# A change to a kernel

A Trainium2 kernel in raw Bass for eight cores. Each change is traced through the code before it is run; then its result is given, and at the end why.

## The inputs

The reference program's inputs, by name, type and shape, before any split over the cores:

~~~text
x: float32 [1, 1024, 128]
ctx_1024: float32 [1, 6404, 128]
g_xattn: float32 [2]
g_ffn: float32 [2]
L0_xattn_Wq: float32 [128, 128]
L0_xattn_Wk: float32 [128, 128]
L0_xattn_Wv: float32 [128, 128]
L0_xattn_gru_wih: float32 [384, 128]
L0_xattn_gru_whh: float32 [384, 128]
L0_xattn_gru_bih: float32 [384]
L0_xattn_gru_bhh: float32 [384]
L0_xattn_slot_norm_w: float32 [128]
L0_xattn_input_norm_w: float32 [128]
L0_ffn_centroids: float32 [64, 128]
L0_ffn_expert_biases: float32 [64]
L0_ffn_Ws_up: float32 [128, 64]
L0_ffn_Ws_down: float32 [64, 128]
L0_ffn_W_up: float32 [64, 128, 64]
L0_ffn_W_down: float32 [64, 64, 128]
L1_xattn_Wq: float32 [128, 1024]
L1_xattn_Wkv: float32 [128, 2048]
L1_xattn_Wo: float32 [1024, 128]
L1_xattn_ln_g: float32 [128]
L1_xattn_ln_b: float32 [128]
L1_ffn_w_router: float32 [128, 8]
L1_ffn_w_gating: float32 [128, 8]
L1_ffn_w_gate: float32 [8, 128, 512]
L1_ffn_w_up: float32 [8, 128, 512]
L1_ffn_w_down: float32 [8, 512, 128]
~~~

## The kernel

This version passes the check below. Parts that the changes do not touch are left out, as marked.

~~~python
import math
import concourse.bass as bass
from concourse import mybir
from contextlib import ExitStack
FP32 = mybir.dt.float32
BF16 = mybir.dt.bfloat16
FP16 = mybir.dt.float16
ALU = mybir.AluOpType
ACT = mybir.ActivationFunctionType
AX = mybir.AxisListType
NCORES = 8
P = 128
D = 128
T = 1024
TT = T // P
TO = T // NCORES
M = 6404
FULL = M // P
TAIL = M - FULL * P
UT = -(-M // P)
# ... lines 21 to 23 left out
INNER = HEADS * DH
# ... lines 25 to 28 left out
VAL_SCALE = float(2 ** 20)
SLOT_EPS = 1e-6
# ... lines 31 to 33 left out
CPE = F1 // P
CH1 = E1 * CPE
assert TO == P and T == INNER and CPE == GT
C_WIN, C_WSLOT, C_BIR, C_BIZ, C_BIN, C_BHR, C_BHZ, C_BHN, C_LNG, C_LNB = range(10)
def top(ap):
    return ap.bitcast(BF16).rearrange("p (n b) -> p b n", b=2)[:, 1, :]
def half(h):
    return slice(512 * h, 512 * h + 512)
def tile(i):
    return slice(P * i, P * i + P)
def keep_awake(k, pe, bank, n):
    for _ in range(n):
        pe.matmul(k.ps[:, bank, :], k.zero_h[:, 0:P], k.zero_h[:, :], start=True, stop=True)
class Chain:
    def __init__(self, eng, sem, base=0):
        self.eng, self.sem, self.n = eng, sem, base
    def __call__(self, ins):
        self.n = self.n + 1
        ins.then_inc(self.sem, 1)
        self.eng.wait_ge(self.sem, self.n)
class Core:
# ... lines 55 to 58 left out
    def sem(self, name):
        return self.ctx.enter_context(self.nc.semaphore(name))
def build(nc, a, out):
    with ExitStack() as stack:
        k = Core(nc, stack)
        k.x = k.sb("x_rows", [P, TT, D])
        k.cols = k.sb("cols_sb", [P, 10])
# ... lines 66 to 77 left out
        k.zbias_neg = k.sb("gru_z_bias_less", [P, 1])
# ... lines 79 to 82 left out
        k.n_t = k.sb("ctx_ln_t", [P, UT, 2, P], FP16)
# ... lines 84 to 87 left out
        k.norm_sems = [k.sem(f"own_norm_{n}") for n in ("root", "row", "turned", "ready", "dve")]
        k.ps = stack.enter_context(nc.psum_tensor("ps", [P, 8, 512], FP32))
        k.ld_x, k.ld_small, k.ld_slot_w, k.ld_w0, k.ld_join = (k.sem(f"ld_{n}") for n in ("x", "small", "slot_w", "w0", "join"))
        with ExitStack() as l0:
            k.slots = k.sb("slots_t", [P, T], FP32, l0)
# ... lines 93 to 96 left out
            k.pth = k.sb("ctx_rms_t_hi", [P, UT * P], FP16, l0)
            k.ptl = k.sb("ctx_rms_t_lo", [P, UT * P], FP16, l0)
# ... lines 99 to 103 left out
            with ExitStack() as at:
                slot_attention(k, at, q)
        with ExitStack() as rest:
            k.w1 = k.sb("ffn1_w", [P, CH1, 3 * P], FP32, rest)
            k.ld_w1 = k.sem("ld_w1")
# ... lines 109 to 115 left out
R = 4
class SlotQueries:
    def __init__(self, k, scope):
        self.k = k
        self.qh, self.ql = (k.sb(n, [P, T], FP16, scope) for n in ("slot_qh", "slot_ql"))
        self.e = k.sb("slot_exps", [P, R, T], FP32, scope)
        self.el = k.sb("slot_exps_lo", [P, R, T], FP16, scope)
        self.t = [self.e[:, n, :] for n in range(R)] + [
            self.el[:, n:n + 2, :].rearrange("p a n -> p (a n)").bitcast(FP32) for n in range(0, R, 2)]
        self.slots_ready, self.sq, self.q_ps, self.ss, self.log, self.root, self.scaled, self.high, self.low = (
            k.sem(f"sq_{n}") for n in ("slots", "sq", "q_ps", "ss", "log", "root", "scaled", "high", "low"))
    def products(self, pe, it, h, q_bank):
        pe.wait_ge(self.slots_ready, 2 * it + h + 1)
        pe.matmul(self.k.ps[:, q_bank, :], self.k.wqk[:, :], self.k.slots[:, half(h)], start=True, stop=True).then_inc(self.q_ps, 1)
    def mean_squares(self, pe, it, h, ss_bank):
        pe.wait_ge(self.sq, 2 * it + h - 1)
        pe.matmul(self.k.ps[:, ss_bank, :], self.k.mean_w[:, :], self.t[0][:, half(h)], start=True, stop=True).then_inc(self.ss, 1)
    def square(self, act, it, h):
        act.wait_ge(self.slots_ready, 2 * it + h + 1)
        act.activation(self.t[0][:, half(h)], self.k.slots[:, half(h)], ACT.Square).then_inc(self.sq, 1)
    def roots(self, act, it, ss_banks):
# ... lines 137 to 143 stand in the diff
        n = 2 * it + h - 1
        dve.wait_ge(self.root, n)
        dve.wait_ge(self.q_ps, n)
        dve.scalar_tensor_tensor(out=self.t[3][:, half(h)], in0=self.k.ps[:, q_bank, :], scalar=self.k.win_s[:, :],
                                 in1=self.t[2][:, half(h)], op0=ALU.mult, op1=ALU.mult).then_inc(self.scaled, 1)
    def highs(self, act, it):
        for h in range(2):
            act.wait_ge(self.scaled, 2 * it + h - 1)
            act.activation(self.qh[:, half(h)], self.t[3][:, half(h)], ACT.Copy).then_inc(self.high, 1)
    def lows(self, dve, it):
        for h in range(2):
            dve.wait_ge(self.high, 2 * it + h - 1)
            dve.tensor_tensor(self.ql[:, half(h)], self.t[3][:, half(h)], self.qh[:, half(h)], ALU.subtract).then_inc(self.low, 1)
def prologue(k, scope, a, q):
    nc, ps = k.nc, k.ps
# ... lines 159 to 162 left out
    x_st = k.sb("n0_stats", [P, TT, 6], FP32, scope)
    x_mv = k.sb("n0_mv", [P, TT, 2], FP32, scope)
    x_sc = k.sb("n0_scale", [P, 2, TT], FP32, scope)
    x_rt = k.sb("n0_root", [P, 2, TT], FP32, scope)
    x_ms = k.sb("n0_mean_squares", [P, TT], FP32, scope)
    x_rs = k.sb("n0_rms_scale", [P, 3, TT], FP32, scope)
# ... lines 169 to 177 left out
    xr = free[:, 5 * INNER:5 * INNER + TT * D].rearrange("p (i d) -> p i d", d=D)
    wvo_sum = k.sb("wvo_sum", [P, D], FP32, scope)
    bias_b = wqv_t[:, 0:TO]
    k.ld_ctx = [k.sem(f"ld_ctx{c}") for c in range(len(CHUNKS))]
    consts, ident_ready, x_stats, x_aggr, x_root, x_scaled, x_ready, x_turned, ms_ready, xr_scaled, xr_ready, xr_turned, xr_copied, q_ps, q_high, d_ch, p_ch = (
        k.sem(n) for n in ("consts", "ident", "x_stats", "x_aggr", "x_root", "x_scaled", "x_ready", "x_turned", "ms_ready", "xr_scaled", "xr_ready", "xr_turned", "xr_copied",
                         "pro_q_ps", "pro_q_high", "pro_dve", "pro_pool"))
    w_turned, wt_ready, w_ps, w_copied = (k.sem(f"sw_{n}") for n in ("turned", "wt", "ps", "copied"))
    stats_done, aggr_done, mask_ready, msq_ready, roots_done, scaled, p_act, p_pool, p_turned, pth_done, ptl_done = (
        k.sem(f"c_{n}") for n in ("stats", "aggr", "mask", "msq", "roots", "scaled", "p_act", "p_pool", "turned", "pth", "ptl"))
    win_ready = k.sem("win_ready")
    vo_ps, vo_done, qk_ps, qk_done, sum_ps, sum_done, bias_ready = (
        k.sem(f"join_{n}") for n in ("vo_ps", "vo", "qk_ps", "qk", "sum_ps", "sum", "bias"))
    groups = [[(g, min(g + GT, hi)) for g in range(lo, hi, GT)] for lo, hi in CHUNKS]
    flat = [g for chunk in groups for g in chunk]
    first = [sum(len(g) for g in groups[:c]) for c in range(len(CHUNKS) + 1)]
    NB = 4
    X_BANK, WT_BANK, W_BANK, XR_BANK, Q_BANK, SUM_BANK = 4, 6, 7, 6, 4, 6
    JOIN = {"vo": (6, 6), "qk": (4, 4)}
    small = ((k.cols, "cols"), (k.gates, "gates"), (k.cent, "cent_t"), (k.bias_e, "bias_e"), (k.rout, "rout_w"))
    LASTC = len(CHUNKS) - 1
    def joined(which, r):
        return [(odd, slice(DH * odd, DH * odd + DH), JOIN[which][r] + odd) for odd in range(2)]
# ... lines 201 to 204 left out
    with nc.Block() as block:
        @block.sync
        def _(sp):
            sp.dma_start(k.x[:, :, :], a["x"].rearrange("(i p) d -> p i d", p=P)).then_inc(k.ld_x, 16)
            body = a["ctx"][0, 0:FULL * P, :].rearrange("(p j) d -> p j d", j=FULL)
            for c, (lo, hi) in enumerate(CHUNKS):
# ... lines 211 to 221 left out
        def _(pool):
# ... lines 223 to 230 left out
            for c, (lo, hi) in enumerate(CHUNKS):
# ... lines 232 to 235 left out
                if c == 0:
                    pool.wait_ge(xr_scaled, 1)
                    for i in range(TT):
                        pool.tensor_scalar(xr[:, i, :], k.x[:, i, :], x_rs[:, 1, i:i + 1], x_rs[:, 2, i:i + 1],
                                           ALU.mult, ALU.add).then_inc(xr_ready, 1)
        @block.vector
        def _(dve):
# ... lines 243 to 246 left out
            dve.memset(k.eps6[:, :], SLOT_EPS).then_inc(consts, 1)
# ... lines 248 to 265 left out
            def stats(c):
# ... lines 267 to 276 left out
                dve.scalar_tensor_tensor(out=msq[:, 0, lo:hi], in0=msq[:, 0, lo:hi], scalar=1e-6, in1=mv[:, lo:hi, 1],
                                         op0=ALU.add, op1=ALU.add).then_inc(msq_ready, 1)
                dve.memset(k.rows[:, lo:hi, D], VAL_SCALE)
            def scales(c):
# ... lines 281 to 286 left out
                dve.tensor_scalar(rms_v[:, lo:hi], recips[:, 0, lo:hi], VAL_SCALE, None, ALU.mult).then_inc(scaled, 1)
# ... lines 288 to 290 left out
                ins = dve.tensor_scalar(k.lnm[:, lo:hi], k.lnm[:, lo:hi], -1.0, 1.0, ALU.mult, ALU.add)
# ... lines 292 to 295 left out
            def lows(c):
                for n in range(first[c], first[c + 1]):
                    lo, hi = flat[n]
                    at = slice(lo * P, hi * P)
                    dve.wait_ge(pth_done, n + 1)
                    dve.scalar_tensor_tensor(out=k.ptl[:, at], in0=ps[:, n % NB, 0:(hi - lo) * P], scalar=1.0 / VAL_SCALE,
                                             in1=k.pth[:, at], op0=ALU.mult, op1=ALU.subtract).then_inc(ptl_done, 1)
# ... lines 303 to 311 left out
            dve.tensor_scalar(k.win_s[:, :], k.cols[:, C_WIN:C_WIN + 1], SLOT_SCALE, None, ALU.mult).then_inc(win_ready, 1)
# ... lines 313 to 321 left out
            for h in range(2):
                dve.wait_ge(q_high, h + 1)
                dve.scalar_tensor_tensor(out=q.ql[:, half(h)], in0=ps[:, Q_BANK + h, :], scalar=k.win_s[:, :],
                                         in1=q.qh[:, half(h)], op0=ALU.mult, op1=ALU.subtract).then_inc(q.low, 1)
# ... lines 326 to 328 left out
        def _(pe):
            def turn(c):
                for n in range(first[c], first[c + 1]):
# ... lines 332 to 338 left out
                    for j in range(lo, hi):
                        ins = pe.transpose(ps[:, n % NB, tile(j - lo)], k.rows[:, j, 0:D], k.ident[:, :])
                    ins.then_inc(p_turned, 1)
            def join(which, lhs, rhs, r, done):
                for s in range(INNER // P // 2):
                    c = r * (INNER // P // 2) + s
                    for odd, at, b in joined(which, r):
                        ins = pe.matmul(ps[:, b, tile(s)], lhs[at, c, :], rhs[at, c, :], start=True, stop=True)
                ins.then_inc(done, 1)
            pe.wait_ge(ident_ready, 1)
            for h in range(2):
                for i in range(4 * h, 4 * h + 4):
                    pe.wait_ge(x_ready, i + 1)
                    ins = pe.transpose(ps[:, X_BANK + h, tile(i - 4 * h)], xn[:, i, :], k.ident[:, :])
                ins.then_inc(x_turned, 1)
# ... lines 354 to 362 left out
            for h in range(2):
                for i in range(4 * h, 4 * h + 4):
                    pe.wait_ge(xr_ready, i + 1)
                    ins = pe.transpose(ps[:, XR_BANK + h, tile(i - 4 * h)], xr[:, i, :], k.ident[:, :])
                ins.then_inc(xr_turned, 1)
            turn(1)
            pe.wait_ge(q.slots_ready, 2)
            for h in range(2):
                pe.wait_ge(xr_copied, h + 1)
                pe.matmul(ps[:, Q_BANK + h, :], k.wqk[:, :], q.t[0][:, half(h)], start=True, stop=True).then_inc(q_ps, 1)
# ... lines 373 to 377 left out
            pe.wait_ge(q.low, 2)
# ... lines 379 to 381 left out
            for c in range(INNER // P):
                ins = pe.matmul(ps[:, SUM_BANK, 0:D], wv_t[:, c, :], wo[:, c, :], start=c == 0, stop=c == INNER // P - 1)
            ins.then_inc(sum_ps, 1)
# ... lines 385 to 390 left out
        def _(act):
            act.preload_act_table(ACT.Sqrt)
            act.wait_ge(consts, 1)
            act.wait_ge(x_aggr, TT)
            act.activation(x_rt[:, 0, :], x_mv[:, :, 1], ACT.Sqrt, bias=k.eps5[:, :]).then_inc(x_root, 1)
            act.wait_ge(x_scaled, 1)
            for i in range(TT):
                act.activation(xn[:, i, :], k.x[:, i, :], ACT.Identity, bias=x_sc[:, 1, i:i + 1],
                               scale=x_sc[:, 0, i:i + 1]).then_inc(x_ready, 1)
            act.wait_ge(ms_ready, 1)
            act.activation(x_rt[:, 1, :], x_ms[:, :], ACT.Sqrt, bias=k.eps6[:, :]).then_inc(x_root, 1)
# ... lines 402 to 405 left out
            def rows(c):
                lo, hi = CHUNKS[c]
                act.wait_ge(scaled, c + 1)
                for j in range(lo, hi):
                    if not on_pool(j):
                        act.activation(k.rows[:, j, 0:D], k.rows[:, j, 0:D], ACT.Copy, scale=rms_v[:, j:j + 1]).then_inc(p_act, 1)
            def highs(c):
                for n in range(first[c], first[c + 1]):
                    lo, hi = flat[n]
                    act.wait_ge(p_turned, n + 1)
                    act.activation(k.pth[:, lo * P:hi * P], ps[:, n % NB, 0:(hi - lo) * P], ACT.Copy,
                                   scale=1.0 / VAL_SCALE).then_inc(pth_done, 1)
            def copy_joined(which, m, r, done, copied, **scale):
                act.wait_ge(done, r + 1)
                for odd, _, b in joined(which, r):
                    act.activation(heads_of(m, r, odd), ps[:, b, :].rearrange("p (s d) -> p s d", d=D), ACT.Copy,
                                   **scale).then_inc(copied, 1)
# ... lines 423 to 427 left out
            for h in range(2):
                act.wait_ge(x_turned, h + 1)
                act.activation(k.slots[:, half(h)], ps[:, X_BANK + h, :], ACT.Copy).then_inc(q.slots_ready, 1)
# ... lines 431 to 434 left out
            act.activation(k.wqk[:, :], ps[:, W_BANK, 0:D], ACT.Copy, scale=k.cols[:, C_WSLOT:C_WSLOT + 1]).then_inc(w_copied, 1)
# ... lines 436 to 438 left out
            act.activation(k.wvi[:, :], ps[:, W_BANK, 0:3 * D], ACT.Copy, scale=k.cols[:, C_WIN:C_WIN + 1]).then_inc(w_copied, 1)
            highs(0)
            for h in range(2):
                act.wait_ge(xr_turned, h + 1)
                act.activation(q.t[0][:, half(h)], ps[:, XR_BANK + h, :], ACT.Copy).then_inc(xr_copied, 1)
# ... lines 444 to 447 left out
            for h in range(2):
                act.wait_ge(q_ps, h + 1)
                act.activation(q.qh[:, half(h)], ps[:, Q_BANK + h, :], ACT.Copy, scale=k.win_s[:, :]).then_inc(q_high, 1)
            copy_joined("vo", k.wvo, 0, vo_ps, vo_done, scale=k.cols[:, C_LNG:C_LNG + 1])
# ... lines 452 to 454 left out
            act.preload_act_table(ACT.Exp)
            copy_joined("vo", k.wvo, 1, vo_ps, vo_done, scale=k.cols[:, C_LNG:C_LNG + 1])
# ... lines 457 to 460 left out
            copy_sum(1, k.o_const)
def slot_attention(k, scope, sq):
    nc, ps, slots = k.nc, k.ps, k.slots
    wvi = k.wvi
    whh = [k.slot_w[:, D * (6 + n):D * (7 + n)] for n in range(3)]
    qh, ql, e, el, t, slots_ready = sq.qh, sq.ql, sq.e, sq.el, sq.t, sq.slots_ready
    LEAD = 3
    CUT, LAST_CUT = 192, 608
    def cut(j):
        return CUT if j < UT - 2 else LAST_CUT
    mx, nb, sums, rec = (k.sb(f"slot_{n}", [P, R, 1], FP32, scope) for n in ("mx", "nb", "sums", "rec"))
    vh, vl = (k.sb(n, [P, R, D + 1], FP16, scope) for n in ("slot_vh", "slot_vl"))
    v32 = k.sb("slot_v32", [P, D + 1], FP32, scope)
    den = k.sb("slot_den", [P, 2, TT], FP32, scope)
# ... lines 475 to 481 stand in the diff
    u_dve, u_act, ut_ps, ut_sb, r_ps, z_ps, n_ps, r_ready, z_ready, zh_ready, rh_ready, n_ready, g_dve, own_turned = (
# ... lines 483 to 489 stand in the diff
    LN_COUNT = (23, 23, UT - 46)
    LN_TILES = [{(8 if it == LAST else 2) * n: sum(LN_COUNT[:it]) + n for n in range(LN_COUNT[it])} for it in range(NITER)]
    def own_only(it):
        return it == LAST
    def tiles(it):
        return range(1 if own_only(it) else TT)
    def halves(it):
# ... lines 497 to 504 stand in the diff
        return (0, 2, 6) if own_only(it) else (0, 2)
    def pair(it, j):
        return score_banks(it)[j % len(score_banks(it))]
    def ln_tile(it, j):
        return LN_TILES[it].get(j)
    def ln_bank(it):
        return 5 if own_only(it) else 7
    with nc.Block() as block:
        @block.tensor
        def _(pe):
            for it in range(NITER):
                n0, own = it * UT, own_only(it)
                if it:
                    sq.products(pe, it, 0, 2)
                    for h in range(2):
                        sq.mean_squares(pe, it, h, h)
                    sq.products(pe, it, 1, 3)
                def scores(j):
# ... lines 523 to 536 stand in the diff
                        if i == 0:
                            pe.wait_ge(vh_ready, n0 + j + 1)
                        pe.matmul(acc[i], top(e[:, q, tile(i)]), vh[:, q, :], start=False, stop=False, skip_group_check=True)
                    for i in tiles(it):
                        if i == 0:
                            pe.wait_ge(vl_ready, n0 + j + 1)
                        pe.matmul(acc[i], top(e[:, q, tile(i)]), vl[:, q, :], start=False, stop=False, skip_group_check=True)
                    for i in tiles(it):
                        if i == 0 and own:
                            pe.wait_ge(el_dve if j % 2 else el_pool, j // 2 + 1)
                        elif i == 0:
                            pe.wait_ge(el_ready, n0 + j + 1)
                        ins = pe.matmul(acc[i], el[:, q, tile(i)], vh[:, q, :], start=False, stop=False, skip_group_check=True)
                    ins.then_inc(pv_done, 1)
                def turn_ln(n):
# ... lines 552 to 554 left out
                    if n >= 1:
                        pe.wait_ge(nt_done, n)
                    pe.matmul(ps[:, ln_bank(it), 0:P], k.n_rows[:, n, 0, :], k.ident_h[:, :], start=True, stop=True)
                    pe.matmul(ps[:, ln_bank(it), P:2 * P], k.n_rows[:, n, 1, :], k.ident_h[:, :], start=True, stop=True).then_inc(nt_ps, 1)
                for n in [i % (1 if own else 3) for i in range(AWAKE if it else 3)]:
                    pe.matmul(ps[:, ACC + n, :], k.zero_h[:, 0:P], k.zero_h[:, :], start=True, stop=False, skip_group_check=True)
                width = halves(it)[0].stop
                def gate(bank, n, h, of_slots, first, stop):
                    lhs, rhs = (whh[n], slots) if of_slots else (wvi[:, n * D:n * D + D], t[4])
                    return pe.matmul(ps[:, bank + h, 0:width], lhs, rhs[:, halves(it)[h]], start=first, stop=stop)
                def early_gates(j):
                    if j in GATES_BESIDE:
                        bank, n = GATES_BESIDE[j]
                        pe.wait_ge(exp_done, n0 + j + 1)
                        for h in range(len(halves(it))):
                            gate(bank, n, h, True, True, False)
                for j in range(LEAD):
                    scores(j)
                if own:
                    for j in range(UT + 1):
                        if j + LEAD < UT:
                            scores(j + LEAD)
                        if j >= 1:
                            early_gates(j - 1)
                            values(j - 1)
                        turn_ln(ln_tile(it, j - 3))
                        if j >= UT - AWAKE_LAST:
                            pe.wait_ge(nt_done, UT)
                            keep_awake(k, pe, ln_bank(it), 1 if j + LEAD < UT else 3 if j < UT else AWAKE_LAST)
# ... lines 584 to 611 stand in the diff
        def _(act):
# ... lines 613 to 619 stand in the diff
                    sq.highs(act, it)
                def turned_ln(n):
                    if n is None:
                        return
                    act.wait_ge(nt_ps, n + 1)
                    act.activation(k.n_t[:, n, :, :], ps[:, ln_bank(it), 0:2 * P].rearrange("p (a n) -> p a n", a=2),
                                   ACT.Copy).then_inc(nt_done, 1)
                def ln_high(n):
                    if n is not None:
                        act.activation(k.n_rows[:, n, 0, :], k.rows[:, n, 0:D], ACT.Identity, bias=k.lnm[:, n:n + 1],
                                       scale=k.lnr[:, n:n + 1]).then_inc(nh_ready, 1)
                def exps(j):
                    b = pair(it, j)
                    act.wait_ge(nb_ready, n0 + j + 1)
                    if j >= R:
                        act.wait_ge(pv_done, n0 + j - R + 1)
                    act.activation(e[:, j % R, :].rearrange("p (h n) -> p h n", h=2), ps[:, b:b + 2, :],
                                   ACT.Exp, bias=nb[:, j % R, :], accum_out=sums[:, j % R, :]).then_inc(exp_done, 1)
                def rows_high(j):
                    act.wait_ge(rec_ready, n0 + j + 1)
                    act.activation(vh[:, j % R, :], k.rows[:, j, :], ACT.Copy, scale=rec[:, j % R, :]).then_inc(vh_ready, 1)
                if own:
# ... lines 642 to 644 left out
                        if j >= 1:
                            rows_high(j - 1)
                        turned_ln(ln_tile(it, j - 6))
                        ln_high(ln_tile(it, j))
                else:
                    for j in range(UT):
                        exps(j)
                        rows_high(j)
                        turned_ln(ln_tile(it, j - 4))
                        ln_high(ln_tile(it, j))
                act.preload_act_table(ACT.Sigmoid)
                if it == 0:
                    act.activation(k.tg[:, :], k.gates[:, :], ACT.Tanh)
                r, z, hn_r, n_t, u_t, z_not = t
                g0, width = gates_before(it), halves(it)[0].stop
# ... lines 660 to 670 stand in the diff
                    act.activation(u_t[:, at], ps[:, GN + h, 0:width], ACT.Copy).then_inc(ut_sb, 1)
                for h, at in enumerate(halves(it)):
                    act.wait_ge(r_ps, g0 + h + 1)
                    act.activation(r[:, at], ps[:, GR + h, 0:width], ACT.Sigmoid, bias=k.bsum[:, 0:1]).then_inc(r_ready, 1)
                    if h:
# ... lines 676 to 682 stand in the diff
        def _(pool):
            for it in range(NITER):
                n0, own = it * UT, own_only(it)
                def ln_low(n):
                    if n is None:
                        return
                    if n >= 1:
                        pool.wait_ge(nl_ready, n)
                    pool.tensor_scalar(n32[:, :], k.rows[:, n, 0:D], k.lnr[:, n:n + 1], k.lnm[:, n:n + 1],
                                       ALU.mult, ALU.add).then_inc(n32_ready, 1)
                    pool.wait_ge(n32_ready, n + 1)
                    pool.wait_ge(nh_ready, n + 1)
                    pool.tensor_tensor(k.n_rows[:, n, 1, :], n32[:, :], k.n_rows[:, n, 0, :], ALU.subtract).then_inc(nl_ready, 1)
                for j in range(UT):
                    q = j % R
                    if own:
                        if j >= R:
                            pool.wait_ge(pv_done, n0 + j - R + 1)
                        if j % 2 == 0:
                            pool.wait_ge(exp_done, n0 + j + 1)
                            pool.tensor_tensor(el[:, q, 0:TO], e[:, q, 0:TO], top(e[:, q, 0:TO]), ALU.subtract).then_inc(el_pool, 1)
                        if j:
                            pool.wait_ge(vl_ready, n0 + j)
                        pool.wait_ge(rec_ready, n0 + j + 1)
                        pool.tensor_scalar(v32[:, :], k.rows[:, j, :], rec[:, q, :], None, ALU.mult).then_inc(v32_ready, 1)
                        pool.wait_ge(v32_ready, j + 1)
                        pool.wait_ge(vh_ready, n0 + j + 1)
                        pool.tensor_tensor(vl[:, q, :], v32[:, :], vh[:, q, :], ALU.subtract).then_inc(vl_ready, 1)
                        ln_low(ln_tile(it, j))
                        continue
                    pool.wait_ge(exp_done, n0 + j + 1)
                    if j >= R:
                        pool.wait_ge(pv_done, n0 + j - R + 1)
                    at = slice(cut(j), T)
                    pool.tensor_tensor(el[:, q, at], e[:, q, at], top(e[:, q, at]), ALU.subtract).then_inc(el_ready, 1)
# ... lines 718 to 724 stand in the diff
            for it in range(NITER):
                n0, own = it * UT, own_only(it)
                if it:
                    for h in range(2):
                        sq.scale(dve, it, h, 2 + h)
                    sq.lows(dve, it)
                def shift(j):
                    q, b = j % R, pair(it, j)
                    dve.wait_ge(s_ready, n0 + j + 1)
                    m_chain(dve.tensor_reduce(mx[:, q, :], ps[:, b:b + 2, :], AX.XY, ALU.max))
                    if j >= R:
                        dve.wait_ge(exp_done, n0 + j - R + 1)
                    dve.tensor_scalar(nb[:, q, :], mx[:, q, :], -1.0, LIFT, ALU.mult, ALU.add).then_inc(nb_ready, 1)
                def scaled(j):
                    q = j % R
                    dve.wait_ge(exp_done, n0 + j + 1)
                    if j >= R:
                        dve.wait_ge(pv_done, n0 + j - R + 1)
                    dve.reciprocal(rec[:, q, :], sums[:, q, :]).then_inc(rec_ready, 1)
                    if own:
                        if j % 2:
                            dve.tensor_tensor(el[:, q, 0:TO], e[:, q, 0:TO], top(e[:, q, 0:TO]), ALU.subtract).then_inc(el_dve, 1)
                        return
                    at = slice(0, cut(j))
                    dve.tensor_tensor(el[:, q, at], e[:, q, at], top(e[:, q, at]), ALU.subtract)
                    dve.wait_ge(rec_ready, n0 + j + 1)
                    dve.wait_ge(vh_ready, n0 + j + 1)
                    dve.scalar_tensor_tensor(out=vl[:, q, :], in0=k.rows[:, j, :], scalar=rec[:, q, :],
                                             in1=vh[:, q, :], op0=ALU.mult, op1=ALU.subtract).then_inc(vl_ready, 1)
                ahead = 2 if own else 1
                for j in range(ahead):
                    shift(j)
                for j in range(UT):
                    if own:
                        scaled(j)
                    if j + ahead < UT:
# ... lines 761 to 791 stand in the diff
class OwnNorm:
    CHAINED = 4
    def __init__(self, k, scope, use):
        self.k, self.use = k, use
        self.xn = k.sb(f"n{use}_rows", [P, D], FP32, scope)
        self.st = k.sb(f"n{use}_st", [P, 6], FP32, scope)
        self.mv = k.sb(f"n{use}_mv", [P, 2], FP32, scope)
        self.sc = k.sb(f"n{use}_sc", [P, 2], FP32, scope)
        self.root = k.sb(f"n{use}_root", [P, 1], FP32, scope)
        self.root_ready, self.row_ready, self.turned, self.ready, self.d_ch = k.norm_sems
    def vector(self, dve):
        chain, k, mv, sc = Chain(dve, self.d_ch, self.CHAINED * (self.use - 1)), self.k, self.mv, self.sc
        chain(dve.bn_stats(self.st[:, :], k.x[:, 0, :]))
        chain(dve.bn_aggr(mv[:, :], self.st[:, :]))
        dve.wait_ge(self.root_ready, self.use)
        chain(dve.reciprocal(sc[:, 0:1], self.root[:, :]))
        chain(dve.scalar_tensor_tensor(out=sc[:, 1:2], in0=mv[:, 0:1], scalar=-1.0, in1=sc[:, 0:1], op0=ALU.mult, op1=ALU.mult))
        dve.tensor_scalar(self.xn[:, :], k.x[:, 0, :], sc[:, 0:1], sc[:, 1:2], ALU.mult, ALU.add).then_inc(self.row_ready, 1)
    AWAKE = 9
    def tensor(self, pe, bank):
        keep_awake(self.k, pe, bank, self.AWAKE)
        pe.wait_ge(self.row_ready, self.use)
        pe.transpose(self.k.ps[:, bank, 0:TO], self.xn[:, :], self.k.ident[:, :]).then_inc(self.turned, 1)
    def scalar(self, act, bank, after=ACT.Exp):
        act.wait_ge(self.d_ch, self.CHAINED * (self.use - 1) + 2)
        act.activation(self.root[:, :], self.mv[:, 1:2], ACT.Sqrt, bias=self.k.eps5[:, :]).then_inc(self.root_ready, 1)
        act.preload_act_table(after)
        act.wait_ge(self.turned, self.use)
        act.activation(self.k.xo_t[:, :], self.k.ps[:, bank, 0:TO], ACT.Copy).then_inc(self.ready, 1)
class FirstExperts:
    UP, TURN, Y = 0, 4, 6
    AHEAD = 4
    def __init__(self, k, scope):
# ... lines 825 to 828 left out
        self.up_ready, self.in_ready, self.h_ready, self.turned, self.ht_ready, self.down_done, self.cw_ready = (
            k.sem(f"f0_{n}") for n in ("up", "in", "h", "turned", "ht", "down", "cw"))
    def cols(self, g):
        return slice(0, len(self.groups[g]) * P)
    def up(self, pe, g):
# ... lines 834 to 836 left out
        out = self.k.ps[:, self.UP + g % self.AHEAD, self.cols(g)].rearrange("p (c n) -> p c n", n=P)
        pe.matmul(out, self.k.xo_t[:, :], self.k.w0[:, cs[0]:cs[-1] + 1, 0:P], start=True, stop=True).then_inc(self.up_ready, 1)
    def turn(self, pe, g):
# ... lines 840 to 842 left out
        for s, _ in enumerate(self.groups[g]):
            ins = pe.transpose(self.k.ps[:, self.TURN + g % 2, tile(s)], self.h[:, g % 2, tile(s)], self.k.ident[:, :])
        ins.then_inc(self.turned, 1)
    def down(self, pe, g):
        pe.wait_ge(self.ht_ready, g + 1)
        for s, c in enumerate(self.groups[g]):
            ins = pe.matmul(self.k.ps[:, self.Y, 0:D], self.ht[:, g % 2, tile(s)], self.k.w0[:, c, P:2 * P],
                            start=c == 0, stop=c == CH0 - 1)
        ins.then_inc(self.down_done, 1)
# ... lines 852 to 862 left out
    def scalar(self, act):
        ps, n = self.k.ps, len(self.groups)
        def inner(g):
# ... lines 866 to 868 left out
            act.activation(self.inner[:, g % 2, self.cols(g)], ps[:, self.UP + g % self.AHEAD, self.cols(g)], ACT.Silu).then_inc(self.in_ready, 1)
        def turned(g):
# ... lines 871 to 873 left out
            act.activation(self.ht[:, g % 2, self.cols(g)], ps[:, self.TURN + g % 2, self.cols(g)], ACT.Copy).then_inc(self.ht_ready, 1)
# ... lines 875 to 879 left out
    def vector(self, dve):
        for g, cs in enumerate(self.groups):
# ... lines 882 to 889 left out
def first_ffn(k, scope, a):
    nc, ps = k.nc, k.ps
# ... lines 892 to 896 left out
    aff_ready, e_ready, zero, d_ch = (k.sem(f"top_{n}") for n in ("aff", "exp", "zero", "dve"))
    NORM_BANK, AFF_BANK = 6, 7
    aff = ps[:, AFF_BANK, 0:E0]
    with nc.Block() as block:
# ... lines 901 to 914 left out
        def _(act):
            norm.scalar(act, NORM_BANK, ACT.Silu)
            act.wait_ge(d_ch, 1)
            act.activation(sig[:, :], aff, ACT.Tanh, scale=0.5).then_inc(e_ready, 1)
# ... lines 919 to 939 left out
class SecondExperts:
    GATE, UP, Y = 0, 2, 4
    def __init__(self, k, scope):
# ... lines 943 to 945 left out
        self.up_ready, self.in_ready, self.h_ready, self.down_done, self.summed, self.cw_ready = (
            k.sem(f"f1_{n}") for n in ("up", "in", "h", "down", "summed", "cw"))
    def up(self, pe, e):
# ... lines 949 to 951 left out
        for m, bank in enumerate((self.GATE, self.UP)):
            for s in range(CPE):
                ins = pe.matmul(k.ps[:, bank + e % 2, tile(s)], k.w1[:, CPE * e + s, tile(m)], k.xo_t[:, :], start=True, stop=True)
            ins.then_inc(self.up_ready, 1)
    def down(self, pe, e):
# ... lines 957 to 960 left out
        for s in range(CPE):
            ins = pe.matmul(k.ps[:, self.Y + e % 2, 0:D], self.h[:, e % 2, tile(s)], k.w1[:, CPE * e + s, tile(2)],
                            start=s == 0, stop=s == CPE - 1)
        ins.then_inc(self.down_done, 1)
# ... lines 965 to 977 left out
    def vector(self, dve):
# ... lines 979 to 985 left out
        def summed(e):
# ... lines 987 to 991 left out
            return dve.scalar_tensor_tensor(out=k.x[:, 0, :], in0=k.ps[:, self.Y + e % 2, 0:D], scalar=self.cw[:, e:e + 1],
                                            in1=k.x[:, 0, :], op0=ALU.mult, op1=ALU.add).then_inc(self.summed, 1)
# ... lines 994 to 999 left out
    nc, ps = k.nc, k.ps
# ... lines 1001 to 1051 left out
def cross_attention(k, scope):
    nc, ps = k.nc, k.ps
# ... lines 1054 to 1062 left out
    qh, ql = (k.sb(n, [P, 2, 512], FP16, scope) for n in ("q_shifted_hi", "q_shifted_lo"))
    e = k.sb("x_exps", [P, R, 512], FP32, scope)
    el = k.sb("x_exps_lo", [P, R, 512], FP16, scope)
# ... lines 1066 to 1074 left out
    SUM_STEP, SUM_HEADS = 3, 2
    DVE_EVERY = 4
    AWAKE, AWAKE_SUMS, AWAKE_END = 5, 4, 9
    def width(n):
# ... lines 1079 to 1104 left out
    s_ready, exp_done, pool_low, dve_low, pv_done = (k.sem(f"x_{n}") for n in ("s", "exp", "pool_low", "dve_low", "pv"))
    side_ready, side_free, kz_ready, qh_ready, ql_ready, o_copied, o_done, y_ch, d_ch = (
        k.sem(f"x_{n}") for n in ("side_ready", "side_free", "kz", "qh", "ql", "o_copied", "o_done", "y", "dve"))
    NORM_BANK, Q_BANK = 7, 0
    with nc.Block() as block:
        @block.tensor
        def _(pe):
            norm.tensor(pe, NORM_BANK)
            pe.wait_ge(norm.ready, norm.use)
            def queries(n):
                for i, h in enumerate(HEAD_GROUPS[n]):
                    ins = pe.matmul(ps[:, Q_BANK + n, tile(i)], k.wqk_h[:, h, :], k.xo_t[:, :], start=True, stop=True)
                ins.then_inc(qk_ps, 1)
            queries(0)
            def side(use):
# ... lines 1120 to 1123 left out
                if kind == "max":
# ... lines 1125 to 1127 left out
                    ins = pe.matmul(o[:, 0:(hi - lo) * P].rearrange("p (t n) -> p t n", n=P), q, k.n_t[:, lo:hi, 0, :],
                                    start=True, stop=True)
                    if g == G - 1:
                        at = (hi - lo) * P
                        ins = pe.matmul(o[:, at:at + TAIL], q, k.n_t[:, FULL, 0, P - TAIL:P], start=True, stop=True)
                elif kind == "shift":
                    pe.wait_ge(kz_ready, n + 1)
                    for i, h in enumerate(HEAD_GROUPS[n]):
                        ins = pe.matmul(o[:, tile(i)], kz[:, h, :], k.ident_h[:, :], start=True, stop=True)
                else:
                    pe.wait_ge(o_copied, n + 1)
                    for i, h in enumerate(heads_of_sum(n, m)):
                        ins = pe.matmul(o[:, (D + 1) * i:(D + 1) * (i + 1)], o_sum[:, tile(SUM_HEADS * m + i)],
# ... lines 1141 to 1152 left out
            def values(u):
                n, j = divmod(u, UT)
                q, w = u % R, width(n)
                if j == 0 and n >= 2:
                    pe.wait_ge(o_copied, n - 1)
                o, eh = ps[:, ACC + n % 2, 0:w], top(e[:, q, 0:w])
                pe.wait_ge(exp_done, u + 1)
                pe.matmul(o, k.n_rows[:, j, 0, :], eh, start=j == 0, stop=False)
                pe.matmul(o, k.n_rows[:, j, 1, :], eh, start=False, stop=False)
                pe.wait_ge(dve_low if is_dve(u) else pool_low, lows_till(u))
                pe.matmul(o, k.n_rows[:, j, 0, :], el[:, q, 0:w], start=False, stop=j == UT - 1).then_inc(pv_done, 1)
# ... lines 1164 to 1185 left out
        def _(act):
# ... lines 1187 to 1191 left out
            def high(n):
# ... lines 1193 to 1223 left out
        def _(dve):
# ... lines 1225 to 1258 left out
            def low(n):
# ... lines 1260 to 1326 left out
~~~

## The check

Each version is built for the chip and then run in the instruction-level simulator with its race detector on. The run must end, and the outputs must be finite and agree with the reference within bounds. A version can fail by a data race, a semaphore race, a deadlock, NaN or inf, wrong values, a read of memory that it has not written, or a refusal by the build. The simulator fills memory that was never written with NaN and refuses most reads of bytes that still belong to an earlier tile.

## Change 1, to the kernel above

~~~diff
--- before.py
+++ after.py
@@ -137,7 +137,6 @@
         for h in range(2):
             act.wait_ge(self.ss, 2 * it + h - 1)
             act.activation(self.t[1][:, half(h)], self.k.ps[:, ss_banks[h], :], ACT.Ln, bias=self.k.eps6[:, :]).then_inc(self.log, 1)
-        for h in range(2):
             act.wait_ge(self.log, 2 * it + h - 1)
             act.activation(self.t[2][:, half(h)], self.t[1][:, half(h)], ACT.Exp, scale=-0.5).then_inc(self.root, 1)
     def scale(self, dve, it, h, q_bank):
@@ -475,7 +474,7 @@
     n32 = k.sb("ctx_ln_f32", [P, D], FP32, scope)
     s_ready, nb_ready, exp_done, el_ready, rec_ready, vh_ready, vl_ready, pv_done, m_dve, v32_ready = (
         k.sem(f"sm_{n}") for n in ("s", "nb", "exp", "el", "rec", "vh", "vl", "pv", "dve", "v32"))
-    den_ready = k.sem("sg_den")
+    den_ready, zn_ready, nz_ready, acc_done = (k.sem(f"sg_{n}") for n in ("den", "zn", "nz", "acc"))
     el_dve, el_pool = k.sem("sm_el_dve"), k.sem("sm_el_pool")
     n32_ready, nh_ready, nl_ready, nt_ps, nt_done = (
         k.sem(f"cn_{n}") for n in ("n32", "nh", "nl", "nt_ps", "nt_done"))
@@ -483,7 +482,7 @@
         k.sem(f"sg_{n}") for n in ("u_dve", "u_act", "ut_ps", "ut_sb", "r_ps", "z_ps", "n_ps", "r", "z", "zh", "rh", "n", "dve", "own_turned"))
     ACC = 4
     acc = [ps[:, ACC + i // 3, (D + 1) * (i % 3):(D + 1) * (i % 3) + D + 1] for i in range(TT)]
-    AWAKE, AWAKE_GATES, AWAKE_LAST = 18, 10, 5
+    AWAKE, AWAKE_GATES, AWAKE_LAST = 9, 10, 5
     GR, GZ, GN, GH = 0, 2, 4, 6
     GATES_BESIDE = {UT - 2: (GZ, 1), UT - 1: (GR, 0)}
     LAST = NITER - 1
@@ -497,8 +496,11 @@
         return [slice(0, TO)] if own_only(it) else [half(0), half(1)]
     def gates_before(it):
         return 2 * it
+    def dens_before(it):
+        return 3 * it
     def u_on_act(i):
         return i // 3 == 1
+    LAST_OF_BANK = (2, 5, 7)
     def u_before(it, on_act):
         return it * sum(u_on_act(i) == on_act for i in range(TT))
     def score_banks(it):
@@ -523,14 +525,37 @@
                     held = len(score_banks(it))
                     if j >= held:
                         pe.wait_ge(exp_done, n0 + j - held + 1)
+                    if j == 0 and it:
+                        for h in range(2):
+                            pe.wait_ge(sq.high, 2 * it + h - 1)
+                            o = ps[:, pair(it, j) + h, :]
+                            pe.matmul(o, k.pth[:, tile(j)], qh[:, half(h)], start=True, stop=False)
+                            pe.matmul(o, k.ptl[:, tile(j)], qh[:, half(h)], start=False, stop=False)
+                        for h in range(2):
+                            pe.wait_ge(sq.low, 2 * it + h + 1)
+                            ins = pe.matmul(ps[:, pair(it, j) + h, :], k.pth[:, tile(j)], ql[:, half(h)], start=False, stop=True)
+                        ins.then_inc(s_ready, 1)
+                        return
                     for h in range(2):
                         if j == 0:
-                            pe.wait_ge(sq.low, it * 2 + h + 1)
+                            pe.wait_ge(sq.low, h + 1)
                         o = ps[:, pair(it, j) + h, :]
                         pe.matmul(o, k.pth[:, tile(j)], qh[:, half(h)], start=True, stop=False)
                         pe.matmul(o, k.pth[:, tile(j)], ql[:, half(h)], start=False, stop=False)
                         ins = pe.matmul(o, k.ptl[:, tile(j)], qh[:, half(h)], start=False, stop=True)
                     ins.then_inc(s_ready, 1)
+                def last_values():
+                    j, q = UT - 1, (UT - 1) % R
+                    pe.wait_ge(vh_ready, n0 + j + 1)
+                    pe.wait_ge(vl_ready, n0 + j + 1)
+                    pe.wait_ge(el_ready, n0 + j + 1)
+                    for i in range(TT):
+                        pe.matmul(acc[i], top(e[:, q, tile(i)]), vh[:, q, :], start=False, stop=False, skip_group_check=True)
+                        pe.matmul(acc[i], top(e[:, q, tile(i)]), vl[:, q, :], start=False, stop=False, skip_group_check=True)
+                        ins = pe.matmul(acc[i], el[:, q, tile(i)], vh[:, q, :], start=False, stop=False, skip_group_check=True)
+                        if i in LAST_OF_BANK:
+                            ins.then_inc(acc_done, 1)
+                    pe.sem_inc(pv_done, 1)
                 def values(j):
                     q = j % R
                     for i in tiles(it):
@@ -584,28 +609,36 @@
                 else:
                     for j in range(UT):
                         early_gates(j)
-                        values(j)
+                        if j == UT - 1:
+                            last_values()
+                        else:
+                            values(j)
                         if j + LEAD < UT:
                             scores(j + LEAD)
                         turn_ln(ln_tile(it, j - 1))
-                    pe.wait_ge(nt_done, sum(LN_COUNT[:it + 1]))
-                    gate(GH, 2, 1, True, True, True)
                 for i in tiles(it):
-                    by_act = sum(u_on_act(m) for m in range(max(i + 1, 3 if i < 4 else 6)))
-                    pe.wait_ge(u_dve, u_before(it, False) + (1 if own else max(i + 1, 3 if i < 4 else 6) - by_act))
-                    if by_act and not own:
+                    copied = 1 if own else max(i + 1, 3 if i < 4 else 6)
+                    by_act = 0 if own else sum(u_on_act(m) for m in range(copied))
+                    pe.wait_ge(u_dve, u_before(it, False) + copied - by_act)
+                    if by_act:
                         pe.wait_ge(u_act, u_before(it, True) + by_act)
                     ins = pe.transpose(ps[:, GN + i // 4, tile(i % 4)], t[3][:, tile(i)], k.ident[:, :])
                     if i % 4 == 3 or own:
                         ins.then_inc(ut_ps, 1)
-                gate(GH, 2, 0, True, True, True)
+                if own:
+                    gate(GH, 2, 0, True, True, True)
+                else:
+                    pe.wait_ge(nt_done, sum(LN_COUNT[:it + 1]))
+                    gate(GH, 2, 1, True, True, True)
                 for h in range(len(halves(it))):
                     pe.wait_ge(ut_sb, gates_before(it) + h + 1)
                     gate(GR, 0, h, False, False, True).then_inc(r_ps, 1)
+                    if h == 0 and not own:
+                        gate(GH, 2, 0, True, True, True)
                     gate(GZ, 1, h, False, False, True).then_inc(z_ps, 1)
                     gate(GN, 2, h, False, True, True).then_inc(n_ps, 1)
-                pe.wait_ge(r_ready, gates_before(it) + 1)
-                keep_awake(k, pe, GR, AWAKE_GATES)
+                pe.wait_ge(z_ready, gates_before(it) + 1)
+                keep_awake(k, pe, GZ, AWAKE_GATES)
             pe.wait_ge(slots_ready, 2 * NITER + 1)
             pe.transpose(ps[:, 0, 0:P], slots[:, 0:TO], k.ident[:, :]).then_inc(own_turned, 1)
         @block.scalar
@@ -613,7 +646,7 @@
             for it in range(NITER):
                 n0, own = it * UT, own_only(it)
                 if it:
-                    act.preload_act_table(ACT.Ln)
+                    act.preload_act_table_set("natural_log_exp_and_others")
                     for h in range(2):
                         sq.square(act, it, h)
                     sq.roots(act, it, (0, 1))
@@ -660,11 +693,11 @@
                 last = len(halves(it)) - 1
                 def new(h, at):
                     act.wait_ge(rh_ready, g0 + h + 1)
-                    act.activation(n_t[:, at], hn_r[:, at], ACT.Tanh, bias=k.cols[:, C_BIN:C_BIN + 1]).then_inc(n_ready, 1)
+                    act.activation(ps[:, GR + h, 0:width], hn_r[:, at], ACT.Tanh, bias=k.cols[:, C_BIN:C_BIN + 1]).then_inc(n_ready, 1)
                 if not own:
-                    act.wait_ge(den_ready, it + 1)
                     for i in tiles(it):
                         if u_on_act(i):
+                            act.wait_ge(den_ready, dens_before(it) + i // 3 + 1)
                             act.activation(n_t[:, tile(i)], acc[i][:, 0:D], ACT.Copy, scale=den[:, 1, i:i + 1]).then_inc(u_act, 1)
                 for h, at in enumerate(halves(it)):
                     act.wait_ge(ut_ps, g0 + h + 1)
@@ -676,7 +709,6 @@
                         new(h - 1, halves(it)[h - 1])
                     act.wait_ge(z_ps, g0 + h + 1)
                     act.activation(z[:, at], ps[:, GZ + h, 0:width], ACT.Sigmoid, bias=k.bsum[:, 1:2]).then_inc(z_ready, 1)
-                    act.activation(z_not[:, at], ps[:, GZ + h, 0:width], ACT.Sigmoid, bias=k.zbias_neg[:, :], scale=-1.0)
                 new(last, halves(it)[last])
             act.preload_act_table(ACT.Sqrt)
         @block.gpsimd
@@ -718,7 +750,8 @@
                     ln_low(ln_tile(it, j))
                 for h, at in enumerate(halves(it)):
                     pool.wait_ge(z_ready, gates_before(it) + h + 1)
-                    pool.tensor_tensor(t[1][:, at], t[1][:, at], slots[:, at], ALU.mult).then_inc(zh_ready, 1)
+                    pool.tensor_scalar(t[5][:, at], t[1][:, at], -1.0, 1.0, ALU.mult, ALU.add).then_inc(zn_ready, 1)
+                    pool.tensor_tensor(t[3][:, at], t[1][:, at], slots[:, at], ALU.mult).then_inc(zh_ready, 1)
         @block.vector
         def _(dve):
             m_chain, g_chain = Chain(dve, m_dve), Chain(dve, g_dve)
@@ -761,31 +794,53 @@
                         shift(j + ahead)
                     if not own:
                         scaled(j)
-                r, zh, hn_r, n_t, u_t, z_not = t
+                r, z, hn_r, zh, u_t, z_not = t
+                n_t = zh
                 g0, width = gates_before(it), halves(it)[0].stop
-                dve.wait_ge(pv_done, n0 + UT)
-                for n in range(1 if own else 3):
+                def denominators(n):
+                    if own:
+                        dve.wait_ge(pv_done, n0 + UT)
+                    else:
+                        dve.wait_ge(acc_done, 3 * it + n + 1)
                     m = min(3, len(tiles(it)) - 3 * n)
+                    of = slice(3 * n, 3 * n + m)
                     sums_n = ps[:, ACC + n, 0:m * (D + 1)].rearrange("p (i d) -> p i d", d=D + 1)[:, :, D]
-                    ins = dve.tensor_scalar(den[:, 0, 3 * n:3 * n + m], sums_n, SLOT_EPS * VAL_SCALE, None, ALU.add)
-                g_chain(ins)
-                dve.reciprocal(den[:, 1, 0:len(tiles(it))], den[:, 0, 0:len(tiles(it))]).then_inc(den_ready, 1)
-                dve.wait_ge(den_ready, it + 1)
-                for i in tiles(it):
-                    if own or not u_on_act(i):
+                    g_chain(dve.tensor_scalar(den[:, 0, of], sums_n, SLOT_EPS * VAL_SCALE, None, ALU.add))
+                    dve.reciprocal(den[:, 1, of], den[:, 0, of]).then_inc(den_ready, 1)
+                def averages(n):
+                    dve.wait_ge(den_ready, dens_before(it) + n + 1)
+                    for i in range(3 * n, min(3 * n + 3, len(tiles(it)))):
                         dve.tensor_scalar(n_t[:, tile(i)], acc[i][:, 0:D], den[:, 1, i:i + 1], None, ALU.mult).then_inc(u_dve, 1)
+                denominators(0)
+                if not own:
+                    denominators(1)
+                averages(0)
+                if not own:
+                    denominators(2)
+                    averages(2)
+                def less_z(h):
+                    dve.wait_ge(n_ready, g0 + h + 1)
+                    dve.wait_ge(zn_ready, g0 + h + 1)
+                    n = ps[:, GR + h, 0:width]
+                    dve.tensor_tensor(n, n, z_not[:, halves(it)[h]], ALU.mult).then_inc(nz_ready, 1)
+                def new_slots(h):
+                    dve.wait_ge(nz_ready, g0 + h + 1)
+                    dve.wait_ge(zh_ready, g0 + h + 1)
+                    at = halves(it)[h]
+                    dve.tensor_tensor(slots[:, at], ps[:, GR + h, 0:width], zh[:, at], ALU.add).then_inc(slots_ready, 1)
                 for h, at in enumerate(halves(it)):
                     dve.wait_ge(r_ready, g0 + h + 1)
                     g_chain(dve.scalar_tensor_tensor(out=hn_r[:, at], in0=ps[:, GH + h, 0:width],
                                                      scalar=k.cols[:, C_BHN:C_BHN + 1], in1=r[:, at],
                                                      op0=ALU.add, op1=ALU.mult))
+                    if h:
+                        less_z(h - 1)
                     dve.wait_ge(n_ps, g0 + h + 1)
                     dve.tensor_tensor(hn_r[:, at], ps[:, GN + h, 0:width], hn_r[:, at], ALU.add).then_inc(rh_ready, 1)
-                for h, at in enumerate(halves(it)):
-                    dve.wait_ge(n_ready, g0 + h + 1)
-                    g_chain(dve.tensor_tensor(hn_r[:, at], n_t[:, at], z_not[:, at], ALU.mult))
-                    dve.wait_ge(zh_ready, g0 + h + 1)
-                    dve.tensor_tensor(slots[:, at], hn_r[:, at], zh[:, at], ALU.add).then_inc(slots_ready, 1)
+                    if h:
+                        new_slots(h - 1)
+                less_z(len(halves(it)) - 1)
+                new_slots(len(halves(it)) - 1)
             dve.wait_ge(own_turned, 1)
             dve.scalar_tensor_tensor(out=k.x[:, 0, :], in0=ps[:, 0, 0:P], scalar=k.tg[:, 0:1], in1=k.x[:, 0, :],
                                      op0=ALU.mult, op1=ALU.add)
~~~

### Trace

1. Hunks in order.
 - `roots`: the two h loops become one (`log`, `root`; t[1], t[2]).
 - Semaphores `zn_ready`, `nz_ready`, `acc_done` are added.
 - `AWAKE` goes from 18 to 9.
 - `dens_before` (3*it) and `LAST_OF_BANK` are added.
 - `scores(0)` for it > 0 is split by `sq.high` and `sq.low`, banks 0 and 1.
 - `last_values` is added: j=50, acc banks 4 to 6, `acc_done`, and `pe.sem_inc(pv_done, 1)`.
 - PE tail: the transposes' waits are rewritten, the gates on GH (banks 6, 7) move, and `keep_awake` moves to GZ (bank 2).
 - ACT: the table is preloaded by set name, tanh goes to ps[GR+h], there are waits per `den_ready`, and z_not is dropped.
 - Pool: t[5] = 1 - z, and zh goes to t[3].
 - DVE: the denominators go per bank, the averages are split, and `less_z` and `new_slots` work in ps[GR+h].

2. Does the merged `roots` loop still find its counts? At it=1, h=0 it waits `ss` 1 and `log` 1; at h=1 it waits 2 and 2. `mean_squares` depends only on `sq`, and both squares are issued before `roots`. There is no cycle.

3. Split `scores(0)`. The prologue adds 2 to `q.low` and uses `q_high`, not `sq.high`. At it=1 the waits are `high` 1, 2 and `low` 3, 4; at it=2 they are 3, 4 and 5, 6. Banks 0 and 1 held the mean squares. `high` for h follows `scaled`, `root` and `log` for the same h, so Ln has read that bank. Each bank has its own start=True. Banks 2 and 3 held the query products; `scores(1)` comes after `low` 4, hence after `scaled`. Both are covered.

4. `last_values`. M=6404 gives UT=51, so j=50 and q=2. It waits `vh_ready`, `vl_ready` and `el_ready` n0+51. DVE's own part of el precedes its `vl_ready` increment. Bank 4 closes at i=2, bank 5 at i=5 and bank 6 at i=7, where `acc_done` reaches 3*it+1, +2, +3. Matmuls complete in program order, so a value of 1 covers every write to bank 4.

5. Is `pe.sem_inc(pv_done, 1)` a semaphore race? The PSUM page of the Trainium skill warns that a sequencer operation waits only for dispatch, so this increment may land before the increment of values(49).
 - Waits in this pass reach at most n0+47, in exps(50), `scaled(50)` and Pool at j=50. All three are passed before `vh_ready`, `el_ready` and `vl_ready` reach n0+51, which PE awaits first.
 - The next wait is 52, in exps(4) of it=1. It needs the increment of a matmul issued later. Own uses `values` only.
 - The early increment can satisfy no printed wait wrongly.

6. Denominators at it=0. DVE runs den(0) and den(1), giving `den_ready` 2, then averages(0) with wait 1, then den(2) giving 3, then averages(2) with wait 3. ACT waits 0+1+1=2 for i=3..5 and reads bank 5, while DVE reads bank 4 or 6. At it=2 own, `dens_before` is 6 and the wait of 7 is met by its one reciprocal. The target t[3] is e slot 3, last used at j=47, which PE has finished before `acc_done` rises.

7. Transposes. i=0 has copied=3 and by_act=0, so `u_dve` 3: bank 4 has been evacuated. i=3 waits `u_dve` 3 and `u_act` 1. i=4 has copied=6, so `u_dve` 3 and `u_act` 3: bank 5 has been read by ACT, and by den(1), which precedes averages(0). i=7 waits `u_dve` 5, so bank 6 is free afterwards. Own at it=2 waits `u_dve` 10+1=11, which exists.

8. Moved GH gates. `gate(GH, 2, 1, ...)` writes bank 7 after `nt_done`, before the h loop, so `r_ps` for h=1 covers it. Own issues GH for h=0 before the loop too. For the other passes the order at h=0 is now:
 `gate(GR, 0, h, False, False, True).then_inc(r_ps, 1)`
 `if h == 0 and not own: gate(GH, 2, 0, True, True, True)`
 `gate(GZ, 1, h, ...).then_inc(z_ps, 1)`
 `gate(GN, 2, h, ...).then_inc(n_ps, 1)`
 The GH matmul comes after the `r_ps` increment and carries none itself; only `z_ps` and later increments cover it.

9. Who reads bank 6? DVE, at h=0: `dve.wait_ge(r_ready, g0 + h + 1)` and then `scalar_tensor_tensor(out=hn_r[:, at], in0=ps[:, GH + h, 0:width], ...)`. Its `dve.wait_ge(n_ps, g0 + h + 1)` comes after that read. Does `r_ready` cover the gate? At it=0, ACT waits `r_ps` 1, runs the sigmoid from bank 0 and raises `r_ready` to 1. ACT's `z_ps` wait comes later. The ACT work before it hangs on `ut_ps` 1 and 2, raised by the transposes, which also precede the gate. DVE's earlier waits are `acc_done` and `den_ready`, older still.

10. So at it=0 the PE write of ps[:, 6, 0:512] and the DVE read of it have no path between them. PE completes GR at h=0; then ACT's sigmoid runs beside PE's GH matmul, and DVE may start while that matmul is streaming. Queue order on PE says nothing to DVE. The sigmoid's duration may hide the overlap in time, but it is no ordering. In the old code the GH gate came before GR, so `r_ps` covered it. The same gap recurs at it=1. It is also a possible PSUM bank collision on bank 6.

11. Remaining places.
 - tanh into ps[GR+h]: it waits `rh_ready`, which follows `r_ready`, so the sigmoid has read the bank. ACT and DVE write fp32 there, which is legal.
 - `less_z` has one PSUM tensor input and one SBUF input; so has `new_slots`.
 - Pool's t[5] is el slots 2 and 3, written after `z_ready`, which follows `z_ps` and every PE read. t[3] is overwritten by zh after the transposes have read it.
 - `keep_awake` on bank 2 waits `z_ready` g0+1, after ACT's only remaining read of it.
 - The next pass's mean squares in banks 0 and 1 wait on `sq`, which follows `slots_ready` for the same half.
 - `AWAKE` 9 still covers the three accumulator banks.

12. Weighing. No cycle, illegal operand or unwritten read is found on the printed lines. The preload by set name rests on a builder call that is not shown. The missing edge from `gate(GH, 2, 0, ...)` to the DVE read of bank 6 exists on every schedule and is met in the first pass, so the race detector is expected to report it: a data race in PSUM between PE's write and DVE's read.

Verdict before the run: it fails with a data race (chance of passing: 4 in 100).

### Result

The version failed with a data race.

~~~text
PsumBankConflict: PSUM bank conflict (core 0): DVE READ(ps) and the earlier PE WRITE(ps) both use PSUM bank 6, partitions 0-31, and nothing orders them: the earlier instruction is PE instruction #1708 and engine DVE is only synchronized with PE instructions through #1707.
Prior Instruction I-2601 :  PE Matmult out=[dt.float32@ps_set+3072:[[4096, 128], [1, 512]]] in=[dt.float32@slots_t_set:[[1024, 128], [1, 512]], dt.float32@slot_w_set+1024:[[1152, 128], [1, 128]]] start_tensor_calc=True stop_tensor_calc=True tile_size=(128, 128) tile_position=(0, 0) 
Current Instruction I-7859 : DVE TensorScalarPtr wait:S[sg_r]>=1 out=[dt.float32@slot_exps_set+2048:[[4096, 128], [1, 512]]] in=[dt.float32@ps_set+3072:[[4096, 128], [1, 512]], dt.float32@cols_sb_set+7:[[10, 128], [1, 1]], dt.float32@slot_exps_set:[[4096, 128], [1, 512]]] op0=AluOpType.add reverse0=False op1=AluOpType.mult reverse1=False apply_transpose=False is_tensor_scalar_addr=False is_scalar_tensor_tensor=True is_tensor_tensor_scan=False negate_second_output=False  update:S[sg_dve]++1
~~~

## Trying a fix

Steps 8 to 10 of the trace found this fault. PE #1708 is the h = 0 GH matmul into bank 6 (offset 3072), and `sg_r` >= 1 covers PE only through #1707, the GR matmul. The DVE read needs a `z_ps` wait; this keeps the change's early `r_ps` increment.

~~~diff
--- before.py
+++ after.py
@@ -831,4 +831,5 @@
                 for h, at in enumerate(halves(it)):
                     dve.wait_ge(r_ready, g0 + h + 1)
+                    dve.wait_ge(z_ps, g0 + h + 1)
                     g_chain(dve.scalar_tensor_tensor(out=hn_r[:, at], in0=ps[:, GH + h, 0:width],
                                                      scalar=k.cols[:, C_BHN:C_BHN + 1], in1=r[:, at],
~~~

PE issues GH for h = 0 before the GZ matmul that raises `z_ps`, so the new wait covers #1708 in every pass. PE raises `z_ps` without waiting for DVE between GH and GZ, and each pass adds one count per half, so no cycle or missing count arises. The remaining risk is a second fault hidden behind this one, such as the `pe.sem_inc(pv_done, 1)` or the PSUM updates in banks 0 and 1. Chance of passing: 82 in 100.

The patched version passed the check.

The run confirms that waiting for `z_ps` closes the conflict; the patched version was not run on a chip. It cures the fault with slightly more order than needed: DVE's `scalar_tensor_tensor` also waits for the GZ matmul, at h = 1 and in the own pass without need. "The DVE read needs a `z_ps` wait" is too narrow: issuing GH before GR inside the loop would do, with a later `r_ps`.

## Why change 1 failed

A wait on a matmul's increment covers that matmul and those before it, since matmuls complete in program order, and none after it. In the passing kernel the same gate stood before the loop, so `r_ps` covered it.

On a chip the edge is missing too. The PSUM page of the Trainium skill says the hardware does not arbitrate a PE write against a DVE read of one bank and quadrant, and that colliding reads mostly return wrong data. The sigmoid may hide the overlap in time; not run.

The trace in hindsight. The forecast was right, with the right cause. Steps 8 to 10 decided it, and they hold. Recounting the other numbers (51 tiles, `acc_done` 3*it+1 to 3*it+3, `u_dve` 3, 5 and 11) finds them right.

The patched version passes with `pe.sem_inc(pv_done, 1)`, the merged `roots`, the split first scores and the preload by set name unchanged, so those doubts are closed for the simulator only. Step 12 left the preload to a builder call that is not shown.

To carry over. When a matmul is moved past the matmul whose increment used to cover it, find each later read or write of its PSUM bank by another engine and check that it waits, directly or through a further engine, for an increment on that matmul or a later one.
